# A change to a kernel

A Trainium2 kernel in raw Bass. Each change is traced through the code before it is run; then its result is given, and at the end why.

## The inputs

From the reference program:

~~~python
kernel_name = 'mk_prb_d2_jaxref_r8_4d9aff'
~~~

The reference program's inputs, by name, type and shape:

~~~text
L0_attn_x: float32 [4, 1024, 256]
L0_attn_w_dq: float32 [256, 96]
L0_attn_g_q: float32 [96]
L0_attn_w_uq: float32 [96, 3072]
L0_attn_w_dkv: float32 [256, 64]
L0_attn_w_kr: float32 [256, 64]
L0_attn_g_kv: float32 [64]
L0_attn_w_uk: float32 [64, 2048]
L0_attn_w_uv: float32 [64, 2048]
L0_attn_w_o: float32 [2048, 256]
L0_ffn_W0: float32 [1024, 256]
L0_ffn_bias0: float32 [1024]
L0_ffn_W1: float32 [256, 1024]
L0_ffn_bias1: float32 [256]
L1_attn_W_q: float32 [256, 256]
L1_attn_W_kv: float32 [256, 256]
L1_attn_W_o: float32 [256, 256]
L1_ffn_gate_w: float32 [256, 768]
L1_ffn_up_w: float32 [256, 768]
L1_ffn_down_w: float32 [768, 256]
L1_ffn_gate_scale: float32 [768]
L1_ffn_up_scale: float32 [768]
L1_ffn_down_scale: float32 [256]
~~~

## The kernel

This version passes the check below. Parts that the changes do not touch are left out, as marked.

~~~python
from contextlib import ExitStack
import concourse.bass as bass
from concourse import mybir
F32 = mybir.dt.float32
F16 = mybir.dt.float16
BF16 = mybir.dt.bfloat16
U32 = mybir.dt.uint32
ALU = mybir.AluOpType
ACT = mybir.ActivationFunctionType
AX_X = mybir.AxisListType.X
P = 128
HALF = 512
WUP = 64.0
WO1UP = 16.0
FDOWN = 1.0 / 64
LN_EPS = 1e-5
RMS_EPS = 1e-6
def two_layer_kernel(nc, a, out):
    B, S, D = a["x"].shape
    T = S // P
    QL, KL, ROPE = 96, 64, 64
    LAT = QL + KL + ROPE
    NP = a["w_pe"].shape[1]
    H = 2 * NP
# ... lines 25 to 28 left out
    DC = D // P
    STEPS = 2 * T
    TASKS = 3 * T
    LAST = NP // 2 - 1
    with ExitStack() as ctx:
        def sb(name, shape, dt):
            return ctx.enter_context(nc.sbuf_tensor(name, shape, dt))
        def sem(name):
            return ctx.enter_context(nc.semaphore(name))
        ps = ctx.enter_context(nc.psum_tensor("ps", [P, 8, HALF], F32))
# ... lines 39 to 72 left out
        kT_h, kT_l = [kTe_h, kTo_h], [kTe_l, kTo_l]
        v_h, v_l = (sb(f"v_{x}", [P, T, KL], F16) for x in "hl")
        negmax = sb("negmax", [P, STEPS], F32)
        rowsum = sb("rowsum", [P, STEPS], F32)
# ... lines 77 to 122 left out
        QT = reg_q[:, :].bitcast(F16).rearrange("p (r e j n) -> p r e j n", r=2, e=2, j=2)
# ... lines 124 to 139 left out
        N = {}
        def per_row(name, n):
            s = sem(name)
            N[id(s)] = n
            return s
# ... lines 145 to 184 left out
        q_mm = per_row("q_mm", 6 * NP)
        q_ev = per_row("q_ev", 6 * NP)
        q_add = per_row("q_add", 4 * NP)
        q_hi = per_row("q_hi", 4 * NP)
# ... lines 189 to 194 left out
        pt_lo = per_row("pt_lo", TASKS * NP)
        pv_done = per_row("pv_done", STEPS * NP)
        rinv_done = per_row("rinv_done", STEPS // 4 * NP)
        o_done = per_row("o_done", STEPS // 4 * NP)
        ot_tr = per_row("ot_tr", 2 * T)
        ot_hi = per_row("ot_hi", 2 * T)
        ot_lo = per_row("ot_lo", 2 * T)
        op_mm = per_row("op_mm", T)
        op_add = per_row("op_add", T)
        ff_mm = per_row("ff_mm", 2 * NF0)
        ff_act = per_row("ff_act", 2 * NF0)
        fe_mm = per_row("fe_mm", T)
        fe_ev = per_row("fe_ev", T)
        fe_add = per_row("fe_add", T)
        sp_mm = per_row("sp_mm", T)
        sp_cp = per_row("sp_cp", T)
        sp_sq = per_row("sp_sq", T)
        sp_ss = per_row("sp_ss", T)
        sp_sd = per_row("sp_sd", 1)
        sp_rr = per_row("sp_rr", 1)
        sp_n = per_row("sp_n", T)
        sp_run = per_row("sp_run", T - 2)
        g_mm = per_row("g_mm", 2 * NF1)
        u_mm = per_row("u_mm", 2 * NF1)
        g_act = per_row("g_act", 2 * NF1)
        fz_done = per_row("fz_done", 2 * NF1)
        f_hi = per_row("f_hi", 2 * NF1)
        f_lo = per_row("f_lo", 2 * NF1)
        cs_mm = per_row("cs_mm", T)
        cs_m = per_row("cs_m", T)
        cs_y = per_row("cs_y", 2 * T)
        yt_tr = per_row("yt_tr", T)
        yt_hi = per_row("yt_hi", T)
        yt_lo = per_row("yt_lo", T)
        l1_mm = per_row("l1_mm", T)
        l1_ev = per_row("l1_ev", T)
        def wait(eng, s, b, n):
            eng.wait_ge(s, b * N[id(s)] + n)
        def bank(i, n=HALF):
            return ps[:, i, 0:n]
        ORDER = [T - 1 - k // 2 if k % 2 == 0 else k // 2 for k in range(T)]
        def step_of(s):
            i = ORDER[s % T]
            return s % STEPS // T, i, 1 + (i >= T // 2)
        def o_slot(i):
            return {0: 0, 1: 1, T - 2: 2, T - 1: 3}.get(i, i - 2)
        def tasks_before(s):
            return 3 * (s // 2) + 2 * (s % 2)
        def first(dp):
            return isinstance(dp, int) and dp == 0
        def last(dp):
            return isinstance(dp, int) and dp == LAST
        Q_AT = {0: 0, 1: 1, 4: 2, 5: 3, 8: 4, 9: 5}
        QH_AT = {4: 0, 7: 1, 11: 2, 13: 3}
        AHEAD = {2: ([], [("turn", 0), ("turn", 1)]), 3: ([("turn", 2), ("turn", 3)], [("latent", 0), ("latent", 1)]),
                 4: ([("latent", 2), ("latent", 3)], [("latent", 4), ("latent", 5)]),
                 5: ([("latent", 6), ("latent", 7)], [("normal", 0)]),
                 6: ([("turn_latent", 0), ("turn_latent", 1)], [("turn_latent", 2), ("turn_latent", 3)]),
                 7: ([("turn_latent", 4), ("turn_latent", 5)], [("query", 0), ("query", 1)]),
                 8: ([("query", 2), ("query", 3), ("low", 0)], [("low", 1), ("query", 4), ("query", 5)]),
                 9: ([("low", 2)], [("low", 3)])}
        TURNS = [(0, 0), (1, 0), (0, 1), (0, 2), (1, 1), (1, 2)]
        CHUNK = 768
        ROUND = 7
        def round_float8(eng, ops, done, before, w, o, m, c):
            cs = slice(c * CHUNK, (c + 1) * CHUNK)
            w, o = w[:, cs], o[:, :, :].rearrange("p k n -> p (k n)")[:, cs]
            n = before * ROUND
            ops.tensor_scalar(m, m, 2.0 ** -6, 1.5 * 2.0 ** 20, ALU.max, ALU.mult).then_inc(done, 1)
            eng.wait_ge(done, n + 1)
            ops.tensor_tensor(w, w, m, ALU.add).then_inc(done, 1)
            eng.wait_ge(done, n + 2)
            ops.tensor_tensor(w, w, m, ALU.subtract).then_inc(done, 1)
            eng.wait_ge(done, n + 3)
            ops.tensor_tensor(m, w, w, ALU.mult).then_inc(done, 1)
            eng.wait_ge(done, n + 4)
            ops.tensor_scalar(m, m, 448.0 ** 2, 3e38, ALU.is_gt, ALU.mult).then_inc(done, 1)
            eng.wait_ge(done, n + 5)
            ops.tensor_scalar(m, m, 3e38, 0.0, ALU.mult, ALU.mult).then_inc(done, 1)
            eng.wait_ge(done, n + 6)
            ops.tensor_tensor(o, w, m, ALU.add).then_inc(done, 1)
            eng.wait_ge(done, n + 7)
        block = ctx.enter_context(nc.Block())
        @block.sync
        def _(sp):
            def load(done, *pairs):
                for dst, src in pairs:
                    sp.dma_start(dst, src).then_inc(done, 16)
            def flat_k(w, k):
                return w.rearrange("p (k n) -> p k n", k=k)
            def by_rows(w):
                return w.rearrange("(k p) n -> p k n", p=P)
            load(in_gate, (flat_k(s_gate, DC), by_rows(a["gate_w"])))
            load(in_small, (ident[:, :], a["consts"][0]), (s_mask, a["consts"][3]), (s_lat, a["w_lat"]),
                 (gq[:, :], a["g_q"]), (gkv[0:KL, :], a["g_kv"]), (gkv[KL:P, :], a["g_kv"]))
            sp.wait_ge(w_const, 1)
            load(in_small, (ge[0:KL, :], a["g_kv"]), (go[KL:P, :], a["g_kv"]))
            load(x_in, (xn, a["x"][0].rearrange("(t p) n -> p t n", p=P)))
            load(in_query, (s_uqT, a["w_uqT"]), (s_ukT, a["w_ukT"]),
                 (s_wq[:, :, 0, 64:128], a["w_pe"][:, :, 0, :]), (s_wq[:, :, 1, 0:64], a["w_pe"][:, :, 1, :]),
                 (s_wq[:, :, 2, 0:128], a["w_pe"][:, :, 2:4, :].rearrange("p r j n -> p r (j n)")))
            load(in_up, (flat_k(s_up, DC), by_rows(a["up_w"])))
            load(in_rot, (cos_t[:, :, :], a["cs"][0]), (sin_t[:, :, :], a["cs"][1]),
                 (st[:, :], a["rot"][2]), (ct_e[:, :], a["rot"][0]), (ct_o[:, :], a["rot"][1]))
            sp.wait_ge(w_mm, 1)
            load(in_down, (flat_k(s_down, NF1), by_rows(a["down_w"])))
# ... lines 301 to 309 left out
            def store(b):
                for t in range(T):
                    sp.wait_ge(row_free, b * T + t + 2)
                    sp.dma_start(out[b, t * P:(t + 1) * P, :], outb[:, t % 2, :]).then_inc(stored[t % 2], 16)
                for s in stored:
                    sp.wait_ge(s, b * (16 * T // 2) + 16 * T // 2)
# ... lines 316 to 322 left out
        def _(pe):
            def product3(o, l_h, l_l, r_h, r_l, start=True, stop=True):
                nc.tensor.matmul(o, l_h, r_h, start=start, stop=False)
                nc.tensor.matmul(o, l_h, r_l, start=False, stop=False)
                return nc.tensor.matmul(o, l_l, r_h, start=False, stop=stop)
            def fold_queries():
                pe.wait_ge(in_query, 16 * 5)
                for h in range(H):
                    mm = nc.tensor.matmul(ps[0:QL, h // 8, h % 8 * 64:h % 8 * 64 + 64], s_uqT[:, h, :], s_ukT[:, h, :],
                                          start=True, stop=True)
                mm.then_inc(w_mm, 1)
# ... lines 334 to 346 left out
            def fold_outputs(g, where):
                for r in range(2):
                    for e in range(2):
                        h = 4 * g + 2 * r + e
                        mm = nc.tensor.matmul(ps[64 * e:64 * e + 64, where, r * D:(r + 1) * D], s_uvT[:, h, :],
                                              s_wo[:, h, :], start=True, stop=True)
                mm.then_inc(w_mm, 1)
            def turn(b, L, g):
                wait(pe, L["xn"], b, 2 * g + 2)
                if g >= 2:
                    wait(pe, L["lo"], b, g - 1)
                for k in range(DC):
                    for j in range(2):
                        tr = nc.tensor.transpose(ps[:, 2 + g % 2, 256 * k + P * j:256 * k + P * j + P],
                                                 xn[:, 2 * g + j, k * P:(k + 1) * P], ident[:, :])
                tr.then_inc(L["tr"], 1)
            def latent(b, t):
                wait(pe, ln[0]["lo"], b, 4 if t < 2 else t // 2 + 1)
                if t >= 2:
                    wait(pe, lat_ev, b, t - 1)
                for k in range(DC):
                    tt = slice(t * P, (t + 1) * P)
                    mm = product3(bank(2 + t % 2, LAT), xT_h[:, k, tt], xT_l[:, k, tt], wlat_h[:, k, :],
                                  wlat_l[:, k, :], start=(k == 0), stop=(k == DC - 1))
                mm.then_inc(lat_mm, 1)
            def turn_latent(b, n):
                half, what = TURNS[n]
                if n == 0:
                    wait(pe, kq_n, b, 1)
                if n == 2:
                    wait(pe, k_rot, b, 1)
                if n >= 2:
                    wait(pe, kq_lo, b, n - 1)
                src, lo, w = ((qn, 0, QL), (kcat, 0, P), (kcat, 64, P))[what]
                for i in range(4):
                    tr = nc.tensor.transpose(ps[0:w, 2 + n % 2, P * i:P * i + P],
                                             src[:, 4 * half + i, lo:lo + w], ident[:, :])
                tr.then_inc(kq_tr, 1)
            def query(b, pair, j, where):
                half, r = 1 - j // 3, (2, 0, 1)[j % 3]
                hs = slice(HALF * half, HALF * half + HALF)
                product3(bank(where), wq_h[:, pair, r, :], wq_l[:, pair, r, :], qT_h[:, hs], qT_l[:, hs]).then_inc(q_mm, 1)
            def scores(b, dp, s):
                head, i, banks = step_of(s)
                r = s // STEPS
                if s % STEPS in (0, 1, T):
                    wait(pe, q_lo, b, 8 * dp + 4 * r + {0: 1, 1: 3, T: 4}[s % STEPS])
                if not (first(dp) and s < 2):
                    wait(pe, exp_done, b, dp * 2 * STEPS + s - 1)
                l_h, l_l = (QT[:, r, head, x, i * P:(i + 1) * P] for x in range(2))
                for c in range(banks):
                    w = min((i + 1) * P - c * HALF, HALF)
                    o = ps[:, 2 * (s % 2) + c, 0:w]
                    k_h, k_l = kT_h[head][:, c * HALF:c * HALF + w], kT_l[head][:, c * HALF:c * HALF + w]
                    mm = product3(o, l_h, l_l, k_h, k_l, stop=(c < banks - 1))
                    if c == banks - 1:
                        mm = nc.tensor.matmul(o[:, w - P:w], identb[:, :], maskb[:, :], start=False, stop=True)
                mm.then_inc(qk_done, 1)
            def turn_probs(b, dp, s):
                head, i, banks = step_of(s)
                wait(pe, exp_done, b, dp * 2 * STEPS + s + 1)
                for c in range(banks):
                    n = tasks_before(s) + c
                    if not (first(dp) and n < 3):
                        wait(pe, pt_lo, b, dp * 2 * TASKS + n - 2)
                    for j in range(4 * c, min(4 * c + 4, i + 1)):
                        tr = nc.tensor.transpose(ps[:, 3 + n % 3, (j - 4 * c) * P:(j - 4 * c + 1) * P],
                                                 prob[:, s % 4, j * P:(j + 1) * P], ident[:, :])
                    tr.then_inc(pt_ready, 1)
            def values(b, dp, s):
                head, i, banks = step_of(s)
                wait(pe, pt_lo, b, dp * 2 * TASKS + tasks_before(s + 1))
                if s % 4 == 0 and not (first(dp) and s == 0):
                    wait(pe, o_done, b, dp * 2 * (STEPS // 4) + s // 4)
                slot = o_slot(i)
                o = ps[:, 6, slot * KL:(slot + 1) * KL]
                for j in range(i + 1):
                    mm = product3(o, pT_h[:, s % 2, j * P:(j + 1) * P], pT_l[:, s % 2, j * P:(j + 1) * P],
                                  v_h[:, j, :], v_l[:, j, :], start=(j == 0), stop=(j == i))
                mm.then_inc(pv_done, 1)
            def double_pair(b, dp):
                for s in range(2 * STEPS):
                    scores(b, dp, s)
                    if not (first(dp) and s < 3):
                        turn_probs(b, dp, s - 3)
                    j = Q_AT.get(s % STEPS)
                    r = s // STEPS
                    if j is not None and not (last(dp) and r == 1):
                        wait(pe, q_ev, b, dp * 12 + 6 * r + 6 + j)
                        query(b, 2 * dp + r + 1, j, 7)
                    if not (first(dp) and s < 4):
                        values(b, dp, s - 4)
            def turn_out(b, t):
                for c in range(2):
                    if t >= 2:
                        wait(pe, ot_lo, b, 2 * (t - 2) + c + 1)
                    for j in range(4):
                        tr = nc.tensor.transpose(ps[:, 2 * (t % 2) + c, j * P:(j + 1) * P],
                                                 o_sb[:, t, (4 * c + j) * P:(4 * c + j + 1) * P], ident[:, :])
                    tr.then_inc(ot_tr, 1)
            def project(b, t):
                wait(pe, ot_lo, b, 2 * t + 2)
                if t >= 2:
                    wait(pe, op_add, b, t - 1)
                for r in range(NP):
                    rs_ = slice(r * P, (r + 1) * P)
                    mm = product3(bank(6 + t % 2, D), pT_h[:, t % 2, rs_], pT_l[:, t % 2, rs_], wb_h[:, r, :],
                                  wb_l[:, r, :], start=(r == 0), stop=(r == NP - 1))
                mm.then_inc(op_mm, 1)
            def hidden(b, n):
                half, f = n // NF0, n % NF0
                if n >= 2:
                    wait(pe, ff_act, b, n - 1)
                for k in range(DC):
                    for w in (w0_h, w0_l):
                        mm = nc.tensor.matmul(bank(4 + n % 2), w[:, k, f * P:(f + 1) * P],
                                              xT_h[:, k, half * HALF:(half + 1) * HALF],
                                              start=(k == 0 and w is w0_h), stop=(k == DC - 1 and w is w0_l))
                mm.then_inc(ff_mm, 1)
            def feed_out(b, t):
                wait(pe, ff_act, b, NF0 * (t // 4 + 1))
                if t < 2:
                    wait(pe, ot_lo, b, 2 * T)
                else:
                    wait(pe, fe_ev, b, t - 1)
                for f in range(NF0):
                    for w in (w1_h, w1_l):
                        mm = nc.tensor.matmul(bank(t % 2, D), dT[:, f, t * P:(t + 1) * P], w[:, f, :],
                                              start=(f == 0 and w is w1_h), stop=(f == NF0 - 1 and w is w1_l))
                mm.then_inc(fe_mm, 1)
            def spectra(b, t):
                wait(pe, ln[1]["lo"], b, t // 2 + 1)
                if t >= 2:
                    wait(pe, sp_sq, b, t - 1)
                for k in range(DC):
                    tt = slice(t * P, (t + 1) * P)
                    mm = product3(bank(4 + t % 2), xT_h[:, k, tt], xT_l[:, k, tt], wsp_h[:, k, :], wsp_l[:, k, :],
                                  start=(k == 0), stop=(k == DC - 1))
                mm.then_inc(sp_mm, 1)
            def gate_up(b, n):
                half, f = n // NF1, n % NF1
                if n >= 2:
                    wait(pe, g_act, b, n - 1)
                    wait(pe, fz_done, b, n - 1)
                for w, at, done in ((gate_w, 0, g_mm), (up_w, 2, u_mm)):
                    for k in range(DC):
                        for x in (xT_h, xT_l):
                            mm = nc.tensor.matmul(bank(at + n % 2), w[:, k, f * P:(f + 1) * P],
                                                  x[:, k, half * HALF:(half + 1) * HALF],
                                                  start=(k == 0 and x is xT_h), stop=(k == DC - 1 and x is xT_l))
                    mm.then_inc(done, 1)
            def cumulate(b, t):
                wait(pe, sp_n, b, t + 1)
                if t >= 2:
                    wait(pe, sp_run, b, t - 1)
                    wait(pe, cs_m, b, t - 1)
                mm = nc.tensor.matmul(bank(4 + t % 2, D), tri[:, :], spec[:, t, D:2 * D], start=True, stop=(t == 0))
                if t:
                    before = spec[:, 0, D:2 * D] if t == 1 else run[:, t, :]
                    mm = nc.tensor.matmul(bank(4 + t % 2, D), ones[:, :], before, start=False, stop=True)
                mm.then_inc(cs_mm, 1)
            def turn_prod(b, t):
                wait(pe, cs_y, b, 2 * t + 2)
                if t >= 2:
                    wait(pe, yt_lo, b, t - 1)
                for k in range(DC):
                    tr = nc.tensor.transpose(ps[:, 6 + t % 2, k * P:(k + 1) * P], prod[:, t % 2, k * P:(k + 1) * P],
                                             ident[:, :])
                tr.then_inc(yt_tr, 1)
            def outputs(b, t):
# ... lines 517 to 520 left out
                for k in range(DC):
                    product3(bank(t % 2, D), sT_h[:, t % 2, k, :], sT_l[:, t % 2, k, :], wo1_h[:, k, :], wo1_l[:, k, :],
                             start=(k == 0), stop=(k == DC - 1))
                for f in range(NF1):
                    for x in (fT_h, fT_l):
                        mm = nc.tensor.matmul(ps[:, t % 2, D:2 * D], x[:, f, t * P:(t + 1) * P], down_w[:, f, :],
                                              start=(f == 0 and x is fT_h), stop=(f == NF1 - 1 and x is fT_l))
                mm.then_inc(l1_mm, 1)
            def first_query(b, j):
                wait(pe, kq_lo, b, min(j + 5, 6))
                if j >= 2:
                    wait(pe, q_ev, b, j - 1)
                query(b, 0, j, 2 + j % 2)
            def ahead(b, items):
                for kind, n in items:
                    if kind == "turn":
                        turn(b, ln[0], n)
                    elif kind == "latent":
                        latent(b, n)
                    elif kind == "turn_latent":
                        turn_latent(b, n)
                    elif kind == "query":
                        first_query(b, n)
            def row(b, following):
                double_pair(b, 0)
                with pe.Fori(1, LAST) as dp:
                    double_pair(b, dp)
                double_pair(b, LAST)
                for s in range(2 * STEPS, 2 * STEPS + 4):
                    if s < 2 * STEPS + 3:
                        turn_probs(b, LAST, s - 3)
                    values(b, LAST, s - 4)
                wait(pe, o_done, b, NP * STEPS // 4)
                turn_out(b, 0)
                for t in range(T):
# ... lines 556 to 566 left out
                for t in range(T):
                    spectra(b, t)
                    if t == 2 or t == 3:
                        turn(b, ln[1], t)
                pe.wait_ge(w_qp, 3 * ROUND)
# ... lines 572 to 589 left out
                if following:
                    wait(pe, l1_ev, b, T)
                    wait(pe, v_lo, b + 1, 1)
                    wait(pe, q_ev, b + 1, 6)
            pe.wait_ge(in_small, 16 * 8)
            fold_queries()
# ... lines 596 to 612 left out
            wait(pe, v_lo, 0, 1)
            wait(pe, q_ev, 0, 6)
            with pe.Fori(0, B - 1) as b:
                row(b, True)
            row(B - 1, False)
        @block.scalar
        def _(act):
            def copy(o, i, **kw):
                return nc.scalar.activation(o, i, ACT.Copy, **kw)
            def fold_queries():
                act.wait_ge(in_query, 16 * 5)
                act.wait_ge(w_mm, 1)
                for e in range(2):
                    src = ps[0:QL, 0:2, :].rearrange("p c (r e n) -> p (c r) e n", e=2, n=64)[:, :, e, :]
                    copy(s_wq[:, :, e, 64 * e:64 * e + 64], src).then_inc(w_cp, 1)
                act.wait_ge(w_cp, 2)
                act.wait_ge(w_const, 3)
                copy(wq_h[:, :, :, :], s_wq, scale=gq[:, 0:1]).then_inc(w_hi, 1)
            def roots(b, L, half):
                wait(act, L["mv"], b, 4 * half + 4)
                hs = slice(4 * half, 4 * half + 4)
                nc.scalar.activation(sd[:, hs], mv[:, hs, 1], ACT.Sqrt, bias=eps[:, 0:1]).then_inc(L["sd"], 1)
            def normalise(b, half):
                wait(act, ln0_shift, b, half + 1)
                for t in range(4 * half, 4 * half + 4):
                    nc.scalar.activation(xn[:, t, :], xn[:, t, :], ACT.Identity, bias=shift[:, t:t + 1],
                                         scale=rstd[:, t:t + 1]).then_inc(ln[0]["xn"], 1)
            def turned(b, L, g):
                wait(act, L["tr"], b, g + 1)
                copy(xT_h[:, :, 256 * g:256 * g + 256], ps[:, 2 + g % 2, :].rearrange("p (k n) -> p k n", k=DC)).then_inc(L["hi"], 1)
            def latent(b, t):
                wait(act, lat_mm, b, t + 1)
                src = bank(2 + t % 2)
                nc.scalar.activation(qn[:, t, :], src[:, 0:QL], ACT.Square, accum_out=ss[:, 0, t:t + 1])
                nc.scalar.activation(kcat[:, t, 0:KL], src[:, QL:QL + KL], ACT.Square, accum_out=ss[:, 1, t:t + 1])
                copy(lat[:, t, :], src[:, 0:LAT]).then_inc(lat_ev, 1)
                if t == T - 1:
                    wait(act, lat_ev, b, T)
                    nc.scalar.activation(rs[:, 0, :], ss[:, 0, :], ACT.Sqrt, bias=eps[:, 1:2], scale=1.0 / QL)
                    nc.scalar.activation(rs[:, 1, :], ss[:, 1, :], ACT.Sqrt, bias=eps[:, 1:2], scale=1.0 / KL).then_inc(lat_sd, 1)
            def turn_latent(b, n):
                if n == 0:
                    wait(act, kq_n, b, 1)
                    copy(v_h[:, :, :], kcat[:, :, 0:KL]).then_inc(v_hi, 1)
                wait(act, kq_tr, b, n + 1)
                half, what = TURNS[n]
                hs = slice(HALF * half, HALF * half + HALF)
                if what == 0:
                    copy(qT_h[:, hs], ps[0:QL, 2 + n % 2, :]).then_inc(kq_hi, 1)
                elif what == 1:
                    copy(kTe_h[:, hs], bank(2 + n % 2), scale=ge[:, 0:1]).then_inc(kq_hi, 1)
                else:
                    copy(kTo_h[:, hs], bank(2 + n % 2), scale=go[:, 0:1]).then_inc(kq_hi, 1)
            def query_hi(b, before, r, i):
                half, e = 1 - i // 2, i % 2
                wait(act, q_add, b, before + i + 1)
                copy(QT[:, r, e, 0, half * HALF:(half + 1) * HALF], qt[1 + e][:, half, :]).then_inc(q_hi, 1)
            def exponent(b, dp, s):
                head, i, banks = step_of(s)
                wait(act, max_done, b, dp * 2 * STEPS + s + 1)
                if not (first(dp) and s < 4):
                    wait(act, pt_ready, b, dp * 2 * TASKS + tasks_before(s - 3))
                if s % 4 == 0 and not (first(dp) and s < STEPS):
                    wait(act, o_done, b, dp * 2 * (STEPS // 4) + s // 4 - STEPS // 4 + 1)
                w = (i + 1) * P
                sum_slot = s % STEPS // 4 * 4 + o_slot(i)
                nc.scalar.activation(prob[:, s % 4, 0:w], ps[:, 2 * (s % 2):2 * (s % 2) + banks, :].rearrange("p c n -> p (c n)")[:, 0:w],
                                     ACT.Exp, bias=negmax[:, s % STEPS:s % STEPS + 1],
                                     accum_out=rowsum[:, sum_slot:sum_slot + 1]).then_inc(exp_done, 1)
            def probs_hi(b, dp, s):
                head, i, banks = step_of(s)
                if not (first(dp) and s < 2):
                    wait(act, pv_done, b, dp * 2 * STEPS + s - 1)
                for c in range(banks):
                    n = tasks_before(s) + c
                    w = min((i + 1) * P - c * HALF, HALF)
                    wait(act, pt_ready, b, dp * 2 * TASKS + n + 1)
                    copy(pT_h[:, s % 2, c * HALF:c * HALF + w], bank(3 + n % 3, w)).then_inc(pt_hi, 1)
            def double_pair(b, dp):
                for s in range(2 * STEPS):
                    if not (first(dp) and s < 1):
                        exponent(b, dp, s - 1)
                    if not (first(dp) and s < 3):
                        probs_hi(b, dp, s - 3)
                    i, r = QH_AT.get(s % STEPS), s // STEPS
                    if i is not None and not (last(dp) and r == 1):
                        query_hi(b, dp * 8 + 4 * r + 4, 1 - r, i)
            def out_hi(b, t):
                for c in range(2):
                    if t >= 2 and c == 0:
                        wait(act, op_mm, b, t - 1)
                    wait(act, ot_tr, b, 2 * t + c + 1)
                    copy(pT_h[:, t % 2, c * HALF:(c + 1) * HALF], bank(2 * (t % 2) + c)).then_inc(ot_hi, 1)
            def gelu(b, n):
                half, f = n // NF0, n % NF0
                wait(act, ff_mm, b, n + 1)
                nc.scalar.activation(dT[:, f, half * HALF:(half + 1) * HALF], bank(4 + n % 2), ACT.Gelu,
                                     bias=bias0[:, f:f + 1], scale=1 / WUP).then_inc(ff_act, 1)
            def ahead(b, items):
                for kind, n in items:
                    if kind == "turn":
                        turned(b, ln[0], n)
                    elif kind == "latent":
                        latent(b, n)
                    elif kind == "turn_latent":
                        turn_latent(b, n)
                    elif kind == "low":
                        query_hi(b, 0, 0, n)
            def turned_prod(b, t):
                wait(act, yt_tr, b, t)
                if t >= 3:
                    wait(act, l1_mm, b, t - 2)
                copy(sT_h[:, (t - 1) % 2, :, :],
                     ps[:, 6 + (t - 1) % 2, 0:D].rearrange("p (k n) -> p k n", k=DC)).then_inc(yt_hi, 1)
            def row(b, following):
                double_pair(b, 0)
                with act.Fori(1, LAST) as dp:
                    double_pair(b, dp)
                double_pair(b, LAST)
                exponent(b, LAST, 2 * STEPS - 1)
                probs_hi(b, LAST, 2 * STEPS - 3)
                probs_hi(b, LAST, 2 * STEPS - 2)
                probs_hi(b, LAST, 2 * STEPS - 1)
                wait(act, pv_done, b, NP * STEPS)
                out_hi(b, 0)
# ... lines 738 to 745 left out
                for t in range(T):
                    if t == 1:
                        roots(b, ln[1], 1)
                    if t == 3 or t == 4:
                        turned(b, ln[1], t - 1)
                    wait(act, sp_mm, b, t + 1)
                    copy(spec[:, t, :], bank(4 + t % 2)).then_inc(sp_cp, 1)
                    if t >= 2:
                        wait(act, sp_ss, b, t - 1)
                    nc.scalar.activation(sq[:, t % 2, :], bank(4 + t % 2), ACT.Square).then_inc(sp_sq, 1)
                wait(act, sp_ss, b, T)
                nc.scalar.activation(rs2[:, :, :], ss2[:, :, :], ACT.Sqrt).then_inc(sp_sd, 1)
                for n in range(2 * NF1 + 1):
                    if n < 2 * NF1:
                        f = n % NF1
                        wait(act, g_mm, b, n + 1)
                        if n >= 2:
                            wait(act, fz_done, b, n - 1)
                        nc.scalar.activation(sil[:, n % 2, :], bank(n % 2), ACT.Silu, scale=gate_s[:, f:f + 1]).then_inc(g_act, 1)
                    if n:
                        half, f = (n - 1) // NF1, (n - 1) % NF1
# ... lines 767 to 813 left out
        def _(dve):
# ... lines 815 to 824 left out
            def split_weights(before, *parts):
                for n, (o, src, scale, h) in enumerate(parts):
                    dve.wait_ge(w_hi, before + n + 1)
                    stt(out=o, in0=src, scalar=scale, in1=h, op0=ALU.mult, op1=ALU.subtract).then_inc(w_lo, 1)
            def stats(b, L, t):
                src = xn if L is ln[0] else xb
                nc.vector.bn_stats(bnst[:, t, :], src[:, t, :]).then_inc(L["stat"], 1)
            def means(b, L, t):
                wait(dve, L["stat"], b, t + 1)
                nc.vector.memset(tick[:, t:t + 1], 0.0)
                nc.vector.bn_aggr(mv[:, t, :], bnst[:, t, :]).then_inc(L["mv"], 1)
            def normalise(b, L, half):
                wait(dve, L["sd"], b, half + 1)
                hs = slice(4 * half, 4 * half + 4)
                nc.vector.reciprocal(rstd[:, hs], sd[:, hs]).then_inc(L["rstd"], 1)
                wait(dve, L["rstd"], b, half + 1)
                if L is ln[0]:
                    stt(out=shift[:, hs], in0=mv[:, hs, 0], scalar=-1.0, in1=rstd[:, hs], op0=ALU.mult,
                        op1=ALU.mult).then_inc(ln0_shift, 1)
                    return
                for t in range(4 * half, 4 * half + 4):
                    ts(xn[:, t, :], xb[:, t, :], mv[:, t, 0:1], rstd[:, t:t + 1], ALU.subtract, ALU.mult).then_inc(L["xn"], 1)
            def turned_lo(b, L, g):
                wait(dve, L["hi"], b, g + 1)
                gs_ = slice(256 * g, 256 * g + 256)
                tt(xT_l[:, :, gs_], ps[:, 2 + g % 2, :].rearrange("p (k n) -> p k n", k=DC), xT_h[:, :, gs_],
                   ALU.subtract).then_inc(L["lo"], 1)
            def normal_latents(b):
                wait(dve, lat_sd, b, 1)
                nc.vector.reciprocal(rr[:, :, :], rs[:, :, :]).then_inc(lat_rr, 1)
                wait(dve, lat_rr, b, 1)
                tt(qn, lat[:, :, 0:QL], rr[:, 0, :].unsqueeze(2).broadcast_to([P, T, QL]), ALU.mult)
                kv_r = rr[:, 1, :].unsqueeze(2).broadcast_to([P, T, KL])
                tt(kcat[:, :, 0:KL], lat[:, :, QL:QL + KL], kv_r, ALU.mult).then_inc(kq_n, 1)
            def turn_latent(b, j):
                if j == 0:
                    wait(dve, v_hi, b, 1)
                    tt(v_l[:, :, :], kcat[:, :, 0:KL], v_h[:, :, :], ALU.subtract).then_inc(v_lo, 1)
                wait(dve, kq_hi, b, j + 1)
                half, what = TURNS[j]
                hs = slice(HALF * half, HALF * half + HALF)
                if what == 0:
                    tt(qT_l[:, hs], ps[0:QL, 2 + j % 2, :], qT_h[:, hs], ALU.subtract).then_inc(kq_lo, 1)
                else:
                    g, h_, l_ = ((ge, kTe_h, kTe_l), (go, kTo_h, kTo_l))[what - 1]
                    stt(out=l_[:, hs], in0=bank(2 + j % 2), scalar=g[:, 0:1], in1=h_[:, hs], op0=ALU.mult,
                        op1=ALU.subtract).then_inc(kq_lo, 1)
            def query_ev(b, before, j, where, lo_before=None):
                half = 1 - j // 3
                wait(dve, q_mm, b, before + j + 1)
                if j % 3 == 0 and lo_before is not None:
                    wait(dve, q_lo, b, lo_before + 2 * (j // 3) + 2)
                table = (st, ct_e, ct_o)[j % 3]
                tt(qt[j % 3][:, half, :], bank(where), table[:, half * HALF:(half + 1) * HALF], ALU.mult).then_inc(q_ev, 1)
            def first_query(b, j):
                query_ev(b, 0, j, 2 + j % 2)
                half, e = 1 - j // 3, j % 3 - 1
                if e >= 0:
                    wait(dve, q_ev, b, j + 1)
                    rows = slice(64, 128) if e == 0 else slice(0, 64)
                    tt(qt[1 + e][rows, half, :], qt[1 + e][rows, half, :], qt[0][rows, half, :], ALU.add).then_inc(q_add, 1)
            def first_low(b, i):
                half, e = 1 - i // 2, i % 2
                wait(dve, q_hi, b, i + 1)
                hs = slice(half * HALF, (half + 1) * HALF)
                tt(QT[:, 0, e, 1, hs], qt[1 + e][:, half, :], QT[:, 0, e, 0, hs], ALU.subtract).then_inc(q_lo, 1)
            def maxima(b, dp, s):
                head, i, banks = step_of(s)
                wait(dve, qk_done, b, dp * 2 * STEPS + s + 1)
                w = (i + 1) * P
                nc.vector.tensor_reduce(negmax[:, s % STEPS:s % STEPS + 1],
                                        ps[:, 2 * (s % 2):2 * (s % 2) + banks, :].rearrange("p c n -> p (c n)")[:, 0:w],
                                        AX_X, ALU.max, negate=True).then_inc(max_done, 1)
            def probs_lo(b, dp, s):
                head, i, banks = step_of(s)
                for c in range(banks):
                    n = tasks_before(s) + c
                    w = min((i + 1) * P - c * HALF, HALF)
                    wait(dve, pt_hi, b, dp * 2 * TASKS + n + 1)
                    cs = slice(c * HALF, c * HALF + w)
                    tt(pT_l[:, s % 2, cs], bank(3 + n % 3, w), pT_h[:, s % 2, cs], ALU.subtract).then_inc(pt_lo, 1)
            def sums(b, dp, s):
                wait(dve, exp_done, b, dp * 2 * STEPS + s + 1)
                nc.vector.reciprocal(rinv[:, s // 4 % 2, :], rowsum[:, s % STEPS - 3:s % STEPS + 1]).then_inc(rinv_done, 1)
            def out_ev(b, dp, s):
                head, i, banks = step_of(s)
                r = s // STEPS
                wait(dve, rinv_done, b, dp * 2 * (STEPS // 4) + s // 4 + 1)
                wait(dve, pv_done, b, dp * 2 * STEPS + s + 1)
                col = (2 * dp + r) * P + KL * head
                near = slice(1, 3) if 2 <= i < T - 2 else slice(0, 4, 3)
                tt(o_sb.rearrange("p (g v) n -> p g v n", v=2)[:, near, :, bass.ds(col, KL)],
                   bank(6, 4 * KL).rearrange("p (g v n) -> p g v n", g=2, v=2),
                   rinv[:, s // 4 % 2, :].rearrange("p (g v) -> p g v", v=2).unsqueeze(3).broadcast_to([P, 2, 2, KL]),
                   ALU.mult).then_inc(o_done, 1)
            def double_pair(b, dp):
                for s in range(2 * STEPS):
                    maxima(b, dp, s)
                    if s % 4 == 3 and not (first(dp) and s < 4):
                        out_ev(b, dp, s - 4)
                    if first(dp) and s == 3:
                        dve.wait_ge(row_free, b * T + 1)
                    if not (first(dp) and s < 3):
                        probs_lo(b, dp, s - 3)
                    if s % 4 == 2 and not (first(dp) and s < 6):
                        sums(b, dp, s - 3)
                    j, r = Q_AT.get(s % STEPS), s // STEPS
                    if j is not None and not (last(dp) and r == 1):
                        query_ev(b, dp * 12 + 6 * r + 6, j, 7, dp * 8 + 4 * r)
            def out_lo(b, t):
                for c in range(2):
                    wait(dve, ot_hi, b, 2 * t + c + 1)
                    cs = slice(c * HALF, (c + 1) * HALF)
                    tt(pT_l[:, t % 2, cs], bank(2 * (t % 2) + c), pT_h[:, t % 2, cs], ALU.subtract).then_inc(ot_lo, 1)
            def multiply(b, t):
                wait(dve, cs_mm, b, t + 1)
                if t >= 2:
                    wait(dve, yt_tr, b, t - 1)
                    wait(dve, cs_y, b, 2 * t - 2)
                c_ps = bank(4 + t % 2, D)
                tt(prod[:, t % 2, :], spec[:, t, 0:D], c_ps, ALU.mult)
                tt(cross[:, t % 2, 0, :], spec[:, t, 32:144], c_ps[:, 144:256], ALU.mult)
                tt(cross[:, t % 2, 1, :], spec[:, t, 144:256], c_ps[:, 32:144], ALU.mult).then_inc(cs_m, 1)
            def ahead(b, items):
                for kind, n in items:
                    if kind == "turn":
                        turned_lo(b, ln[0], n)
                    elif kind == "normal":
                        normal_latents(b)
                    elif kind == "turn_latent":
                        turn_latent(b, n)
                    elif kind == "query":
                        first_query(b, n)
                    elif kind == "low":
                        first_low(b, n)
            def row(b, following):
                double_pair(b, 0)
                with dve.Fori(1, LAST) as dp:
                    double_pair(b, dp)
                double_pair(b, LAST)
                probs_lo(b, LAST, 2 * STEPS - 3)
                probs_lo(b, LAST, 2 * STEPS - 2)
                probs_lo(b, LAST, 2 * STEPS - 1)
                sums(b, LAST, 2 * STEPS - 1)
                out_ev(b, LAST, 2 * STEPS - 1)
                out_lo(b, 0)
                dve.wait_ge(xb_in, b * 16 + 16)
                for t in range(T):
                    if t + 1 < T:
                        out_lo(b, t + 1)
                    wait(dve, op_mm, b, t + 1)
                    stt(out=xb[:, t, :], in0=bank(6 + t % 2, D), scalar=1 / WUP, in1=xb[:, t, :], op0=ALU.mult,
                        op1=ALU.add).then_inc(op_add, 1)
                for t in range(T):
                    wait(dve, fe_mm, b, t + 1)
                    if t >= 2:
                        wait(dve, fe_add, b, t - 1)
                    stt(out=e16[:, t % 2, :], in0=bank(t % 2, D), scalar=1 / WUP, in1=bias1[:, :], op0=ALU.mult,
                        op1=ALU.add).then_inc(fe_ev, 1)
                    wait(dve, fe_ev, b, t + 1)
                    tt(xb[:, t, :], xb[:, t, :], e16[:, t % 2, :], ALU.add).then_inc(fe_add, 1)
                    if t == 4:
                        normalise(b, ln[1], 0)
                    wait(dve, fe_add, b, t + 1)
                    stats(b, ln[1], t)
                    means(b, ln[1], t)
                    if t == 5:
                        turned_lo(b, ln[1], 0)
                        turned_lo(b, ln[1], 1)
                normalise(b, ln[1], 1)
                for t in range(T):
                    if t == 2 or t == 3:
                        turned_lo(b, ln[1], t)
                    wait(dve, sp_sq, b, t + 1)
                    nc.vector.tensor_reduce(ss2[:, t, :].rearrange("p (j h) -> p j h", j=2),
                                            sq[:, t % 2, :].rearrange("p (j c h) -> p j h c", j=2, h=16),
                                            AX_X, ALU.add).then_inc(sp_ss, 1)
                wait(dve, sp_sd, b, 1)
                nc.vector.reciprocal(rr2[:, :, :], rs2[:, :, :]).then_inc(sp_rr, 1)
                for n in range(2 * NF1 + 1):
                    if 2 * NF1 - 2 <= n < 2 * NF1:
                        multiply(b, n - (2 * NF1 - 2))
                    if n < 2 * NF1:
                        f = n % NF1
                        wait(dve, g_act, b, n + 1)
                        wait(dve, u_mm, b, n + 1)
                        if n >= 2:
                            wait(dve, f_lo, b, n - 1)
                        stt(out=fz[:, n % 2, :], in0=bank(2 + n % 2), scalar=up_s[:, f:f + 1], in1=sil[:, n % 2, :],
                            op0=ALU.mult, op1=ALU.mult).then_inc(fz_done, 1)
                    if n:
                        half, f = (n - 1) // NF1, (n - 1) % NF1
                        wait(dve, f_hi, b, n)
                        hs = slice(half * HALF, (half + 1) * HALF)
                        tt(fT_l[:, f, hs], fz[:, (n - 1) % 2, :], fT_h[:, f, hs], ALU.subtract).then_inc(f_lo, 1)
                    if following and 2 <= n <= T + 2:
                        t = n - 2
                        if t == 0:
# ... lines 1023 to 1027 left out
                for t in range(T + 2):
                    if 2 <= t < T:
                        multiply(b, t)
                    if 1 <= t <= T:
                        wait(dve, yt_hi, b, t)
                        tt(sT_l[:, (t - 1) % 2, :, :], ps[:, 6 + (t - 1) % 2, 0:D].rearrange("p (k n) -> p k n", k=DC),
                           sT_h[:, (t - 1) % 2, :, :], ALU.subtract).then_inc(yt_lo, 1)
                    if following and t < 2:
                        normalise(b + 1, ln[0], t)
                    if following and t in AHEAD:
                        ahead(b + 1, AHEAD[t][0])
                    if t >= 2:
# ... lines 1040 to 1043 left out
                        tt(fin[:, u % 2, 0, :], ps[:, u % 2, D:2 * D], down_s[:, :], ALU.mult)
                        stt(out=fin[:, u % 2, 1, :], in0=bank(u % 2, D), scalar=1 / WO1UP, in1=xb[:, u, :], op0=ALU.mult,
                            op1=ALU.add).then_inc(l1_ev, 1)
                    if following and t in AHEAD:
                        ahead(b + 1, AHEAD[t][1])
            def exponents(done, w, m, c):
                nc.vector.tensor_scalar(m.bitcast(U32), w[:, c * CHUNK:(c + 1) * CHUNK].bitcast(U32), 0x7F800000, None,
                                        ALU.bitwise_and).then_inc(done, 1)
            def round_chunk(before, w, o, m, c):
                exponents(w_xz, w, m, c)
                dve.wait_ge(w_xz, before + 1)
                round_float8(dve, nc.vector, w_qz, before, w, o, m, c)
# ... lines 1056 to 1106 left out
        def _(pool):
            tt = nc.gpsimd.tensor_tensor
            def pair_queries(b, pair, r, part):
                half = 1 - part
                wait(pool, q_lo, b, pair * 4 + 2 * part)
                for e in range(2):
                    wait(pool, q_ev, b, pair * 6 + 3 * part + 2 + e)
                    if e:
                        wait(pool, q_add, b, pair * 4 + 2 * part + 1)
# ... lines 1116 to 1123 left out
            def rotate_keys(b):
                wait(pool, lat_ev, b, T)
                x1, x2 = lat[:, :, QL + KL:QL + KL + 32], lat[:, :, QL + KL + 32:LAT]
                tt(ropet[:, 0, :, :], x1, cos_t[:, :, :], ALU.mult)
                tt(ropet[:, 1, :, :], x2, sin_t[:, :, :], ALU.mult)
                tt(ropet[:, 2, :, :], x1, sin_t[:, :, :], ALU.mult)
                tt(ropet[:, 3, :, :], x2, cos_t[:, :, :], ALU.mult).then_inc(rope_m, 1)
                wait(pool, lat_rr, b, 1)
                tt(kcat[:, :, P:P + KL], lat[:, :, QL:QL + KL], rr[:, 1, :].unsqueeze(2).broadcast_to([P, T, KL]), ALU.mult)
                wait(pool, rope_m, b, 1)
                tt(kcat[:, :, KL:KL + 32], ropet[:, 0, :, :], ropet[:, 1, :, :], ALU.subtract)
                tt(kcat[:, :, KL + 32:P], ropet[:, 2, :, :], ropet[:, 3, :, :], ALU.add).then_inc(k_rot, 1)
            def combine(b, t):
                wait(pool, cs_m, b, t + 1)
                p_ = prod[:, t % 2, :]
                tt(p_[:, 32:144], p_[:, 32:144], p_[:, 144:256], ALU.subtract).then_inc(cs_y, 1)
                wait(pool, cs_y, b, 2 * t + 1)
                tt(p_[:, 144:256], cross[:, t % 2, 0, :], cross[:, t % 2, 1, :], ALU.add).then_inc(cs_y, 1)
            def row(b, following):
                with pool.Fori(0, LAST) as dp:
                    for k in range(2):
                        for half in range(2):
# ... lines 1146 to 1162 left out
                for t in range(2, T + 2):
                    if t < T:
                        combine(b, t)
                    if t >= 2:
# ... lines 1167 to 1170 left out
                        tt(outb[:, u % 2, :], fin[:, u % 2, 0, :], fin[:, u % 2, 1, :], ALU.add).then_inc(row_free, 1)
                    if following and t == 5:
                        rotate_keys(b + 1)
                if following:
# ... lines 1175 to 1188 left out
_OUT = ((4, 1024, 256), "float32")
def _layout(i):
    import numpy as np
    H, NOPE, ROPE, VD, S, HD = 16, 128, 64, 128, 1024, 16
# ... lines 1193 to 1198 left out
    d = {
# ... lines 1200 to 1209 left out
        "bias1": np.tile(np.asarray(i["L0_ffn_bias1"]).reshape(1, 256), (128, 1)),
# ... lines 1211 to 1214 left out
        "down_s": np.tile(np.asarray(i["L1_ffn_down_scale"]).reshape(1, 256), (128, 1)),
# ... lines 1216 to 1247 left out
def kernel(**inputs):
    import concourse.bacc as _bacc
    from concourse import mybir as _mybir
    from concourse.bass_utils import run_bass_kernel_spmd as _run
    nc = _bacc.Bacc("TRN2", target_bir_lowering=False, num_devices=1)
    arrays = _layout(inputs)
    aps = {n: nc.dram_tensor(f"in_{n}", v.shape, _mybir.dt.from_np(v.dtype), kind="ExternalInput").ap()
           for n, v in arrays.items()}
    out = nc.dram_tensor("out_x", _OUT[0], _mybir.dt.float32, kind="ExternalOutput").ap()
    two_layer_kernel(nc, aps, out)
    r = _run(nc, [{f"in_{n}": v for n, v in arrays.items()}], core_ids=[0])
    return r.results[0]["out_x"]
~~~

## The check

Each version is built for the chip and then run in the instruction-level simulator with its race detector on. The run must end, and the outputs must be finite and agree with the reference within bounds. A version can fail by a data race, a semaphore race, a deadlock, NaN or inf, wrong values, a read of memory that it has not written, or a refusal by the build. The simulator fills memory that was never written with NaN and refuses most reads of bytes that still belong to an earlier tile. The race detector takes semaphore waits and drains, with what follows from them, as order. Queue order serves between TensorE's matmuls and transposes, except in the row-tile case below; on another engine it does not order a compute instruction's write after an earlier compute instruction's read, whatever the distance. It also counts as data races, when nothing orders them, two engines on one PSUM bank and 32-partition quadrant, reads included; two matmuls from different row tiles of one tiling mode into one bank and quadrant; and two Pool instructions in which different Q7 cores both read or both write the same 16 partitions, the cores being counted from each operand's start partition. A wait on an engine's compute instruction covers its earlier compute instructions. Most reads of SBUF or PSUM bytes last written under another tensor's name are refused, padding included.

## Change 1, to the kernel above

~~~diff
--- before.py
+++ after.py
@@ -244,8 +244,9 @@
             return isinstance(dp, int) and dp == 0
         def last(dp):
             return isinstance(dp, int) and dp == LAST
-        Q_AT = {0: 0, 1: 1, 4: 2, 5: 3, 8: 4, 9: 5}
-        QH_AT = {4: 0, 7: 1, 11: 2, 13: 3}
+        Q_AT = {1: 0, 2: 1, 5: 2, 6: 3, 9: 4, 10: 5}
+        Q_BANK = (6, 6, 7, 7, 6, 6)
+        QH_AT = {4: 0, 8: 1, 12: 2, 14: 3}
         AHEAD = {2: ([], [("turn", 0), ("turn", 1)]), 3: ([("turn", 2), ("turn", 3)], [("latent", 0), ("latent", 1)]),
                  4: ([("latent", 2), ("latent", 3)], [("latent", 4), ("latent", 5)]),
                  5: ([("latent", 6), ("latent", 7)], [("normal", 0)]),
@@ -416,10 +417,14 @@
             def values(b, dp, s):
                 head, i, banks = step_of(s)
                 wait(pe, pt_lo, b, dp * 2 * TASKS + tasks_before(s + 1))
-                if s % 4 == 0 and not (first(dp) and s == 0):
-                    wait(pe, o_done, b, dp * 2 * (STEPS // 4) + s // 4)
+                g, r = s // 4, s // STEPS
+                if s % 4 == 0:
+                    if not (first(dp) and g < 2):
+                        wait(pe, o_done, b, dp * 2 * (STEPS // 4) + g - 1)
+                    if g % 4 < 3 and not (last(dp) and r == 1):
+                        wait(pe, q_ev, b, dp * 12 + 6 * r + 6 + 2 * (g % 4 + 1))
                 slot = o_slot(i)
-                o = ps[:, 6, slot * KL:(slot + 1) * KL]
+                o = ps[:, 6 + g % 2, slot * KL:(slot + 1) * KL]
                 for j in range(i + 1):
                     mm = product3(o, pT_h[:, s % 2, j * P:(j + 1) * P], pT_l[:, s % 2, j * P:(j + 1) * P],
                                   v_h[:, j, :], v_l[:, j, :], start=(j == 0), stop=(j == i))
@@ -432,8 +437,11 @@
                     j = Q_AT.get(s % STEPS)
                     r = s // STEPS
                     if j is not None and not (last(dp) and r == 1):
-                        wait(pe, q_ev, b, dp * 12 + 6 * r + 6 + j)
-                        query(b, 2 * dp + r + 1, j, 7)
+                        if j % 2:
+                            wait(pe, q_ev, b, dp * 12 + 6 * r + 6 + j)
+                        elif j == 4 or not (first(dp) and r == 0):
+                            wait(pe, o_done, b, dp * 2 * (STEPS // 4) + 4 * r + j // 2 - 1)
+                        query(b, 2 * dp + r + 1, j, Q_BANK[j])
                     if not (first(dp) and s < 4):
                         values(b, dp, s - 4)
             def turn_out(b, t):
@@ -914,14 +922,14 @@
                 col = (2 * dp + r) * P + KL * head
                 near = slice(1, 3) if 2 <= i < T - 2 else slice(0, 4, 3)
                 tt(o_sb.rearrange("p (g v) n -> p g v n", v=2)[:, near, :, bass.ds(col, KL)],
-                   bank(6, 4 * KL).rearrange("p (g v n) -> p g v n", g=2, v=2),
+                   bank(6 + s // 4 % 2, 4 * KL).rearrange("p (g v n) -> p g v n", g=2, v=2),
                    rinv[:, s // 4 % 2, :].rearrange("p (g v) -> p g v", v=2).unsqueeze(3).broadcast_to([P, 2, 2, KL]),
                    ALU.mult).then_inc(o_done, 1)
             def double_pair(b, dp):
                 for s in range(2 * STEPS):
                     maxima(b, dp, s)
-                    if s % 4 == 3 and not (first(dp) and s < 4):
-                        out_ev(b, dp, s - 4)
+                    if s % 4 == 0 and not (first(dp) and s < 8):
+                        out_ev(b, dp, s - 5)
                     if first(dp) and s == 3:
                         dve.wait_ge(row_free, b * T + 1)
                     if not (first(dp) and s < 3):
@@ -930,7 +938,7 @@
                         sums(b, dp, s - 3)
                     j, r = Q_AT.get(s % STEPS), s // STEPS
                     if j is not None and not (last(dp) and r == 1):
-                        query_ev(b, dp * 12 + 6 * r + 6, j, 7, dp * 8 + 4 * r)
+                        query_ev(b, dp * 12 + 6 * r + 6, j, Q_BANK[j], dp * 8 + 4 * r)
             def out_lo(b, t):
                 for c in range(2):
                     wait(dve, ot_hi, b, 2 * t + c + 1)
@@ -962,6 +970,7 @@
                 with dve.Fori(1, LAST) as dp:
                     double_pair(b, dp)
                 double_pair(b, LAST)
+                out_ev(b, LAST, 2 * STEPS - 5)
                 probs_lo(b, LAST, 2 * STEPS - 3)
                 probs_lo(b, LAST, 2 * STEPS - 2)
                 probs_lo(b, LAST, 2 * STEPS - 1)
~~~

### Trace

1. The diff, hunk by hunk.
- Tables: `Q_AT` moves each query one step later (1,2,5,6,9,10). `Q_BANK=(6,6,7,7,6,6)` is new. `QH_AT` becomes 4,8,12,14.
- PE `values`: output goes to bank `6 + g % 2`. The `o_done` wait loosens to `g - 1`, and a `q_ev` wait is added for `g % 4 < 3`.
- PE `double_pair`: odd j waits `q_ev`, even j waits `o_done`; the bank is `Q_BANK[j]`.
- DVE `out_ev`: reads bank `6 + s // 4 % 2`.
- DVE `double_pair`: `out_ev(s-5)` at s%4==0 replaces `out_ev(s-4)` at s%4==3. `query_ev` takes `Q_BANK[j]`.
- DVE `row`: adds `out_ev(b, LAST, 27)` after the last pair.

2. Constants: S=1024, T=8, STEPS=16, TASKS=24, H=16, NP=8, LAST=3. ORDER is [7,0,6,1,5,2,4,3]. A double pair has 8 groups of four steps, so the parity of g carries across dp. Per double pair `o_done` rises by 8, `q_ev` by 12 and `pv_done` by 32.

3. Bank calendar, PE loop s mod 16. `values(s-4)` puts group 0 in bank 6 at loops 4-7, group 1 in bank 7 at 8-11, group 2 in bank 6 at 12-15, and group 3 in bank 7 at 0-3 of the next half. `out_ev` of group g is at DVE loop 4g+8, that is 8, 12, 0 and 4. Queries use bank 6 at 1 and 2, bank 7 at 5 and 6, bank 6 at 9 and 10. In program order no query falls inside an open group of its bank. Scores stay in banks 0-2 and transposes in 3-5.

4. Does a query overwrite values not yet evacuated? The wait is `dp*8 + 4*r + j//2 - 1`. j=0 gives 4r-1 completions, so group 4r-2 (bank 6) is out. j=2 gives 4r, so group 4r-1 (bank 7). j=4 gives 4r+1, so group 4r (bank 6). Each is exactly the last group of that bank. At dp=0, r=0, j=4 the value is 1. For j=0 and 2 at dp=0, r=0 no group came before, so the skip fits.

5. Does a query overwrite the preceding query? Odd j waits `q_ev` at before+j, so j-1 has been read. j=4 shares bank 6 with j=1; group 0 at loop 4 has already waited `q_ev` +2 on the same PE queue. j=0 follows the previous j=5, which group 2 waited for with +6.

6. Do values overwrite an unread query? g%4=0 waits +2 (j0, j1, bank 6), g%4=1 waits +4 (j3, bank 7), g%4=2 waits +6 (j5, bank 6). g%4=3 uses bank 7, whose last query j3 is covered by the +4. With dp=LAST, r=1 there are no queries, so `not (last(dp) and r == 1)` agrees.

7. Do values overwrite older values? Group g waits `dp*8 + g - 1` completions, so group g-2 of the same bank is out. At dp=1, s=-4: g=-1, count 6, so the previous double pair's group 5 is done, as needed. r=-1 and g%4=3, so no `q_ev` wait arises. At dp=0 groups 0 and 1 have no predecessor. At step 28 the count is 6, reached by `out_ev(23)` at DVE loop 28.

8. Accumulate bits: each slot's group runs start to stop before the next slot starts. The Trainium skill's PSUM page says `first_mm` clears bits, not data, over the bank, so finished slots keep their sums. A query's first matmul starts afresh over 512 columns, and later values start afresh too.

9. `out_ev` indices. Dp=0: s=8 gives step 3, group 0, bank 6. Dp=1, s=0: step -5, group -2, `rinv` slot 0, bank 6, head 11//8=1, i=ORDER[3]=1, column (2dp-1)*128+64, `pv_done` 32dp-4, `rinv_done` 8dp-1. These match step 27 of the previous double pair. s=4 gives step -1, group 7, bank 7. Tail: loop 28 emits group 5, the added line emits group 6, and the old last line emits group 7. The total is 32 = NP*STEPS//4, each group once.

10. Is `rinv` overwritten while `out_ev` still reads it? `sums` of group g+2 runs at DVE loop 4g+14 into the same slot, after `out_ev` at 4g+8. Queue order is not enough. `sums` waits `exp_done` for step 4g+11, and that exponent waited `max_done` for step 4g+11, a DVE instruction after `out_ev`. A wait on an engine's compute instruction covers its earlier compute instructions, so the read is ordered. In the tail, `sums(31)` follows `out_ev(23)` from loop 28, covered through maxima(31). `out_ev(27)` reads slot 0, while `sums(31)` writes slot 1.

11. `rowsum` reuse: `exponent(4g')` waits for the `out_ev` of group g'-4, emitted at DVE loop 4g'-8. That is early enough, and it implies the corresponding `sums` has read.

12. Is there a cycle? `out_ev` group g needs `values(4g+3)` at PE loop 4g+7, which needs `probs_lo(4g+3)` at DVE loop 4g+6. The `maxima(4g+8)` ahead of it needs only `scores(4g+8)`. PE query j0 at loop 1 needs DVE loop 0; j2 at 5 needs DVE loop 4; j4 at 9 needs DVE loop 8 after its maxima. Values at loops 4, 8 and 12 need `query_ev` at DVE loops 2, 6 and 10. All point backward. In the tail, `out_ev(27)` needs `values(27)` at PE loop 31, whose `pt_lo` came at DVE loop 30, and `sums(27)` at loop 30.

13. High-half timing. Visible Pool waits ask `q_ev` j1, j2, j4 and j5, at loops 2, 5, 9 and 10. ACT `query_hi` at 4, 8, 12 and 14 comes later each time. Pool's part 1 waits part 0's `q_lo`, whose high half i1 is at ACT 8, before ACT 12. The rest of `pair_queries` is left out. Scores of the next pair need +1, +3 and +4 at steps 0, 1 and 8; high half i2 is at ACT 12 and i3 at 14 of the prior half. `query_ev` j3 at loop 6 waits `q_lo` +4, fed by the prior half's ACT 14.

14. Could `qt` or `QT` be overwritten early? `query_ev` j0 and j3 still wait on `q_lo` (+2, +4), unchanged in meaning. `query_hi` is never earlier than before, so slot 1-r of QT is no less free.

15. First touch of bank 6 now comes at loop 1. For b>0 PE waited `l1_ev` T, after DVE's last read of banks 6 and 7, and `yt_lo` covers ACT's reads. For b=0 the where of `fold_outputs` is left out, but scores(1) waits `q_lo` 3, which covers earlier DVE and, through `q_hi`, ACT reads.

16. End of row: PE waits 32 `o_done` before `turn_out(b, 0)` and before `project` writes banks 6 and 7. `o_sb` writes now begin at DVE loop 8, after the `row_free` wait at loop 3.

17. Weighing: no operand changes type or memory, and no count is off. The riskiest new access is the query in bank 6 against group 4r-2's `out_ev`; it is closed by `wait(pe, o_done, ...4 * r + j // 2 - 1)`. Next is values against `query_ev`, closed by the added `q_ev` wait. The forecast is a pass.

Verdict before the run: it passes the check (chance of passing: 93 in 100).

### Result

The version passed the check.

## Why change 1 passed

A near version failed with a data race:

~~~text
PsumBankConflict: PSUM bank conflict (core 0): PE WRITE(ps) and the earlier DVE READ(ps) both use PSUM bank 6, partitions 0-31, and nothing orders them: the earlier instruction is DVE instruction #126 and engine PE is only synchronized with DVE instructions through #125.
Prior Instruction I-12960 : DVE TensorTensor wait:S[pv_done]>=R[DVE_tmp_12884] out=[dt.float32@reg_o_set:[[8192, 128], [6144, 2], [1024, 2], [1, 64]]] in=[dt.float32@ps_set+3072:[[4096, 128], [1, 256]], dt.float32@rinv_set:[[8, 128], [1, 4], [0, 64]]] op=AluOpType.mult  update:S[o_done]++1
[cut]
~~~

From that version to this one (the hunks that bear on the fault; 4 others are left out):

~~~diff
--- before.py
+++ after.py
@@ -417,8 +418,12 @@
                 head, i, banks = step_of(s)
                 wait(pe, pt_lo, b, dp * 2 * TASKS + tasks_before(s + 1))
-                if s % 4 == 0 and not (first(dp) and s < 8):
-                    wait(pe, o_done, b, dp * 2 * (STEPS // 4) + s // 4 - 1)
-                slot = 4 * (s // 4 % 2) + o_slot(i)
-                o = ps[:, 6, slot * KL:(slot + 1) * KL]
+                g, r = s // 4, s // STEPS
+                if s % 4 == 0:
+                    if not (first(dp) and g < 2):
+                        wait(pe, o_done, b, dp * 2 * (STEPS // 4) + g - 1)
+                    if g % 4 < 3 and not (last(dp) and r == 1):
+                        wait(pe, q_ev, b, dp * 12 + 6 * r + 6 + 2 * (g % 4 + 1))
+                slot = o_slot(i)
+                o = ps[:, 6 + g % 2, slot * KL:(slot + 1) * KL]
                 for j in range(i + 1):
                     mm = product3(o, pT_h[:, s % 2, j * P:(j + 1) * P], pT_l[:, s % 2, j * P:(j + 1) * P],
@@ -915,5 +923,5 @@
                 near = slice(1, 3) if 2 <= i < T - 2 else slice(0, 4, 3)
                 tt(o_sb.rearrange("p (g v) n -> p g v n", v=2)[:, near, :, bass.ds(col, KL)],
-                   ps[:, 6, 4 * KL * (s // 4 % 2):4 * KL * (s // 4 % 2) + 4 * KL].rearrange("p (g v n) -> p g v n", g=2, v=2),
+                   bank(6 + s // 4 % 2, 4 * KL).rearrange("p (g v n) -> p g v n", g=2, v=2),
                    rinv[:, s // 4 % 2, :].rearrange("p (g v) -> p g v", v=2).unsqueeze(3).broadcast_to([P, 2, 2, KL]),
                    ALU.mult).then_inc(o_done, 1)
~~~

The tightest place is PE writing values for group g while DVE may still be evacuating group g-1. The new wait, `dp * 2 * (STEPS // 4) + g - 1`, covers only groups through g-2. The banks make that enough: `6 + g % 2` in `values` and `bank(6 + s // 4 % 2, 4 * KL)` in `out_ev` put g-1 in the other bank. Queries are kept clear by `Q_BANK`, the `o_done` waits on j = 0, 2, 4, and the `q_ev` wait in `values`.

The near version had the same loosened wait but kept both groups in bank 6, in halves chosen by `slot = 4 * (s // 4 % 2) + o_slot(i)`. Its message shows DVE #126, an `out_ev` read of 256 columns from `ps_set+3072` (6 × 512, so bank 6, the half of an even group), with PE synchronized only through #125. The PE writer is not printed; likely it is the next group's first values matmul. Disjoint columns do not help: the deciding rule, in the Trainium skill's PSUM page and the message alike, is bank and 32-partition quadrant. The kernel before the change was protected by waiting for `s // 4` completions, which include group g-1.

The trace in hindsight. The forecast was right. Steps 3, 4 and 7 decided it: the bank calendar, the query counts 4r-1, 4r and 4r+1, and the g-1 count matched to group g-2 of the same bank. Step 13 rested partly on left-out `pair_queries`, and step 15 on the left-out `where` of `fold_outputs`. Step 5 lists no predecessor for j=2; that is the prior half's j=3 in bank 7, closed by the +4 wait before group 1. The pass settles, for the simulator, the doubts about Pool timing and the first use of bank 6 at loop 1. Behaviour on a chip: not run.

To carry over. When a change loosens a PSUM reuse wait by one group, check that the group it no longer waits for lies in a different bank or 32-partition quadrant, or is still ordered by another wait or a drain, since two engines' unordered accesses to separate columns of one bank and quadrant still conflict; then recheck every other user of the banks that the groups now alternate through.
